# A change to a kernel

A Trainium2 kernel in raw Bass. Each change is traced through the code before it is run; then its result is given, and at the end why.

## The inputs

From the reference program:

~~~python
kernel_name = 'mk_cond_seq_d4_seqx_r4_11be6b'
~~~

The reference program's inputs, by name, type and shape:

~~~text
x: float32 [16, 256, 288]
cond_1152: float32 [16, 288]
L0_cond_P: float32 [288, 64]
L0_cond_W: float32 [2016, 288]
L0_cond_b: float32 [2016]
L1_cond_W_qkv: float32 [288, 864]
L1_cond_b_qkv: float32 [864]
L1_cond_W_proj: float32 [288, 288]
L1_cond_b_proj: float32 [288]
L1_cond_W_fc1: float32 [288, 1152]
L1_cond_b_fc1: float32 [1152]
L1_cond_W_fc2: float32 [1152, 288]
L1_cond_b_fc2: float32 [288]
L1_cond_W_ada: float32 [288, 1728]
L1_cond_b_ada: float32 [1728]
L2_cond_qkv_w: float32 [288, 864]
L2_cond_qkv_b: float32 [864]
L2_cond_out_w: float32 [288, 288]
L2_cond_out_b: float32 [288]
L2_cond_w1: float32 [288, 1152]
L2_cond_b1: float32 [1152]
L2_cond_w2: float32 [1152, 288]
L2_cond_b2: float32 [288]
L2_cond_ada_w: float32 [288, 1728]
L2_cond_ada_b: float32 [1728]
L3_cond_w_qkv: float32 [288, 864]
L3_cond_b_qkv: float32 [864]
L3_cond_w_proj: float32 [288, 288]
L3_cond_b_proj: float32 [288]
L3_cond_w_fc1: float32 [288, 1152]
L3_cond_b_fc1: float32 [1152]
L3_cond_w_fc2: float32 [1152, 288]
L3_cond_b_fc2: float32 [288]
L3_cond_w_ada: float32 [288, 1728]
L3_cond_b_ada: float32 [1728]
~~~

## The kernel

This version passes the check below. Parts that the changes do not touch are left out, as marked.

~~~python
from contextlib import ExitStack
import concourse.bass as bass
from concourse import mybir
F32 = mybir.dt.float32
F32R = mybir.dt.float32r
ALU = mybir.AluOpType
ACT = mybir.ActivationFunctionType
AX = mybir.AxisListType
P = 128
B, T, C = 16, 256, 288
R = 64
L = 3
H = 16
HD = C // H
KC, NCH = 96, 3
FF = 4 * C
NPAIR = B // 2
SQUARINGS = 8
EPS = 1e-6
MOD_KINDS = (0, 3, 1, 4)
STACK = KC + 2
STACK_LOW = slice(R, KC + 1)
MOD_WIDTH = 2 * P + KC
GATE_START = 4 * MOD_WIDTH
ADA = GATE_START + 2 * C
NG = H // 4
NF = FF // P
QK_ROWS, QK_TILES = 7 * HD, 5
PAIR = 2 * HD
V_START = QK_ROWS * QK_TILES
IN_COLS = V_START + C
QK_USES, UP_USES = 3, 5
PAIR_ROWS, SHIFTED_ROWS = 6 * HD, 6 * HD + 2
SCALE = float(HD) ** -0.5
TILES = 4
TILE_COLS = 2 * MOD_WIDTH
SKEW_COLS = 256
WIDE = 8
PHASES = R // WIDE + 1
ROWS = WIDE + 1
def rotation_setup(nc, dram, keep):
    return
def apply_rotation(nc, dram, keep):
    return
def prepare(nc, dram, keep, early):
    mods, ident = keep["mods"], keep["ident"]
    with ExitStack() as ctx:
        def sb(name, shape, dt=F32):
            return ctx.enter_context(nc.sbuf_tensor(name, shape, dt))
        def sem(name):
            return ctx.enter_context(nc.semaphore(f"{name}_early"))
        def psum(name, shape):
            return ctx.enter_context(nc.psum_tensor(name, shape, F32))
        GATE_PART = 2 * C // TILES
        ROW_COLS = MOD_WIDTH + GATE_PART
        XF = 2 * C
        BOTH = R + WIDE
        TOP, GRAM, ALL = slice(0, R), slice(R, P), slice(0, P)
        TOP_COLS, GRAM_COLS = slice(WIDE, BOTH), slice(0, R)
        cond = sb("cond", [KC, NCH, B])
        silu_c = sb("silu_c", [KC + 1, NCH, B])
        w_ada = sb("w_ada", [KC + 1, 2, NCH, ADA])
        g_rot = sb("rotations", [P, NPAIR, C])
        ef_all = sb("skew_ef", [P, NPAIR * 2 * R])
        v_rot = ef_all[:, :].rearrange("p (q c) -> p q c", c=SKEW_COLS)
        ef = ef_all[:, :].rearrange("p (n m c) -> p n m c", n=NPAIR, m=2)
        a_raw = sb("a_rows", [P, NPAIR, R])
        skew_mask = sb("skew_mask", [P, R])
        a_pos = sb("a_pos", [P, NPAIR, R])
        a_neg = sb("a_neg", [P, NPAIR, R])
        powers = sb("powers", [P, NPAIR, 2, R])
        odd = sb("odd", [P, NPAIR, R])
        even = sb("even", [P, NPAIR, R])
        mod_rows = sb("mod_rows", [P, L, ROW_COLS])
        one = sb("one", [P, 1])
        p_t = sb("p_t", [R, C])
        p_nat = sb("p_nat", [KC, NCH, R])
        unit = sb("unit", [P, BOTH])
        low = sb("low", [P, BOTH])
        mask = sb("mask", [P, BOTH, ROWS])
        eye = sb("eye", [P, WIDE * WIDE])
        block_ones = sb("block_ones", [P, P])
        both = sb("both", [P, 2 * R])
# ... lines 84 to 90 stand in the diff
        spread = sb("spread", [P, WIDE, WIDE])
# ... lines 92 to 98 stand in the diff
        inv_norm = sb("inv_norm", [R, 2, R])
        diag = sb("diag", [R, R])
        inv_beta = sb("inv_beta", [R, 1])
        c_low = sb("c_low", [R, R])
        c_mat = sb("c_mat", [R, R])
        c_t = sb("c_t", [R, 2, R])
        c_twice = sb("c_twice", [P, R])
        u_t = sb("u_t", [P, C])
        x_t = sb("x_t", [KC, 2, NCH, T])
        shared = sb("w_rot_x", [P, R * R * NCH])
        w_rot = [shared[0:KC + 1, n * 1024 * NCH:(n + 1) * 1024 * NCH].rearrange("k (c e) -> k c e", c=NCH) for n in range(4)]
        x_all = shared[:, 0:B * XF].rearrange("p (s t c) -> p s t c", s=B, t=2)
        z_all = shared[:, B * XF:B * XF + NPAIR * T].rearrange("p (n t) -> p n t", t=T)
        f_c = shared[:, B * XF + NPAIR * T:B * XF + NPAIR * (T + R)].rearrange("p (n c) -> p n c", c=R)
        chain_a = psum("chain_a", [P, 512])
        chain_b = psum("chain_b", [P, 512])
        ps_a = psum("ps_a", [P, 512])
        ps_b = psum("ps_b", [P, 512])
        ada_ps = psum("ada_ps", [P, 2, 512])
        xt_ps = psum("xt_ps", [P, 2, 512])
        s_cond = sem("s_cond")
        s_ident = sem("s_ident")
        s_unit = sem("s_unit")
        s_low = sem("s_low")
        s_skew_mask = sem("s_skew_mask")
        s_p = sem("s_p")
        s_p_t = sem("s_p_t")
        s_basis = sem("s_basis")
        s_wada = [sem(f"s_wada{l}") for l in range(L)]
        s_wrot = [sem(f"s_wrot{n}") for n in range(4)]
        s_x = [sem(f"s_x{n}") for n in range(3)]
        s_init = sem("s_init")
        s_fixed = sem("s_fixed")
        s_eye = sem("s_eye")
        s_table = sem("s_table")
        s_ready = sem("s_ready")
        s_twin = sem("s_twin")
        s_silu = sem("s_silu")
        s_skew_ps = sem("s_skew_ps")
        s_v = sem("s_v")
        s_v_st = [sem("s_v_st_sp"), sem("s_v_st_pool")]
        s_a_ld = [sem("s_a_ld_sp"), sem("s_a_ld_pool")]
        s_a_pos = sem("s_a_pos")
        s_a_neg = sem("s_a_neg")
        s_product = sem("s_product")
        s_power = sem("s_power")
        s_odd = sem("s_odd")
        s_even = sem("s_even")
        s_exp = sem("s_exp")
        s_square_ps = sem("s_square_ps")
        s_rows_ps = sem("s_rows_ps")
        s_rows = sem("s_rows")
        s_mods_ps = sem("s_mods_ps")
        s_mods = sem("s_mods")
        s_gates_st = sem("s_gates_st")
        s_xt_ps = sem("s_xt_ps")
        s_xt = sem("s_xt")
        s_z_ps = sem("s_z_ps")
        s_z = sem("s_z")
# ... lines 158 to 165 stand in the diff
        s_whole = sem("s_whole")
        s_whole_a = sem("s_whole_a")
        s_whole_b = sem("s_whole_b")
        s_whole_t = sem("s_whole_t")
        s_spread = sem("s_spread")
        s_eight = sem("s_eight")
        s_both_ps = sem("s_both_ps")
        s_tile = sem("s_tile")
        s_own = sem("s_own")
        s_both = sem("s_both")
        s_reset = sem("s_reset")
        s_norm = sem("s_norm")
        s_norm_col = sem("s_norm_col")
        s_diag = sem("s_diag")
        s_c_low = sem("s_c_low")
        s_c_mat = sem("s_c_mat")
        s_c_ps = sem("s_c_ps")
        s_c_t = sem("s_c_t")
        s_c_twice = sem("s_c_twice")
        s_u_ps = sem("s_u_ps")
        s_u = sem("s_u")
        s_fc_ps = sem("s_fc_ps")
        s_fc = sem("s_fc")
        s_g_ps = sem("s_g_ps")
        s_g = sem("s_g")
        s_d_ps = sem("s_d_ps")
        s_out = sem("s_out")
        block = ctx.enter_context(nc.Block())
        LAST = PHASES - 1
        FILLS = 4 * SQUARINGS
        GROUPS = ((0, 4), (4, 10), (10, B))
        SQUARES = {5: range(0, 8), 6: range(8, 17), 7: range(17, 26), 8: range(26, FILLS)}
        PAIRS = {2: (0,), 3: (1,), 4: (2, 3), 5: (4,), 6: (5,), 7: (6,), 8: (7,)}
        POWERS_AT = 3
        def x_group(s):
            return [n for n, (a, b) in enumerate(GROUPS) if a <= s < b][0]
        def pairs_of(f):
            return slice(2 * (f % 4), 2 * (f % 4) + 2)
        def halves_of(k):
            return GRAM if k == 0 else TOP if k == LAST else ALL
        def in_block(k):
            return slice(WIDE * k, WIDE * k + WIDE)
        a_view = dram["v_scratch"].rearrange("(n two) (i j) -> two i n j", two=2, i=R)
        def skew_store(engine, q, half):
            engine.wait_ge(s_v, q + 1)
            for i in (2 * half, 2 * half + 1):
                n = TILES * q + i
                engine.dma_start(dram["v_scratch"][:, n * SKEW_COLS:(n + 1) * SKEW_COLS],
                                 v_rot[32 * i:32 * i + B, q, :]).then_inc(s_v_st[half], 16)
        def skew_load(engine, q, half):
            for stored in s_v_st:
                engine.wait_ge(stored, 32 * (q + 1))
            rows = slice(R // 4 * q, R // 4 * (q + 1))
            engine.dma_start(a_raw[half * R + rows.start:half * R + rows.stop, :, :], a_view[half, rows]).then_inc(s_a_ld[half], 16)
        @block.sync
        def _(sp):
            sp.dma_start(p_nat[:, :, :], dram["p_nat"]).then_inc(s_p, 16)
            sp.dma_start(cond[:, :, :], dram["cond_t"]).then_inc(s_cond, 16)
            for n in range(4):
                part = slice(n * 1024, (n + 1) * 1024)
                sp.dma_start(w_rot[n][0:KC, :, :], dram["w_rot"][0:KC, :, part]).then_inc(s_wrot[n], 16)
                sp.dma_start(w_rot[n][KC:KC + 1, NCH - 1, :], dram["w_rot"][KC:KC + 1, NCH - 1, part]).then_inc(s_wrot[n], 16)
                if n == 0:
                    sp.dma_start(ident[:, :], dram["ident"]).then_inc(s_ident, 16)
                    sp.dma_start(both[TOP, TOP_COLS], dram["p_t"][:, 0:R]).then_inc(s_p_t, 16)
                    sp.dma_start(both[GRAM, R:2 * R], dram["ident"][0:R, 0:R]).then_inc(s_p_t, 16)
            sp.dma_start(skew_mask[:, :], dram["skew_mask"]).then_inc(s_skew_mask, 16)
            sp.dma_start(p_t[:, :], dram["p_t"]).then_inc(s_basis, 16)
            for q in range(4):
                skew_store(sp, q, 0)
# ... lines 236 to 259 left out
        def _(pool):
# ... lines 261 to 267 left out
            for n, h in enumerate((TOP, GRAM)):
# ... lines 269 to 279 left out
            G.tensor_scalar(rstd[:, 0, :], mean_var[:, :, 1], EPS, None, ALU.add).then_inc(early["s_pow"], 1)
# ... lines 281 to 283 left out
        def _(act):
            A = nc.scalar.activation
            for h, cols in ((GRAM, GRAM_COLS), (TOP, TOP_COLS)):
                act.dma_start(unit[h, cols], dram["ident"][0:R, 0:R]).then_inc(s_unit, 16)
                act.dma_start(low[h, cols], dram["lower"][:, 1, :]).then_inc(s_low, 16)
            act.wait_ge(s_low, 32)
            act.wait_ge(s_fixed, 1)
            act.wait_ge(s_init, 2)
            A(mask[:, :, WIDE], low[:, :], ACT.Copy).then_inc(s_ready, 1)
            act.wait_ge(s_eye, 2)
            act.wait_ge(s_unit, 32)
            def identity_part(k):
                A(tiles[:, k % 2, 0:WIDE, WIDE:2 * WIDE], eye[:, :].rearrange("p (r c) -> p r c", c=WIDE), ACT.Copy).then_inc(s_reset, 1)
                A(tiles[:, k % 2, WIDE, WIDE:2 * WIDE], unit[:, in_block(k)], ACT.Copy).then_inc(s_reset, 1)
            identity_part(0)
            identity_part(1)
            for n in range(2):
                A(whole[:, n, :], unit[:, :], ACT.Copy).then_inc(s_ready, 1)
            act.wait_ge(s_cond, 16)
            A(silu_c[0:KC, :, :], cond[:, :, :], ACT.Silu).then_inc(s_silu, 1)
            act.wait_ge(s_silu, 1)
            A(gram_norm[TOP, 0:1], unit[TOP, 0:1], ACT.Sqrt).then_inc(s_table, 1)
            for half in range(2):
                A(twin[:, half, :], unit[TOP, TOP_COLS], ACT.Copy).then_inc(s_twin, 1)
            def constant_stacks():
                k_stack, v_sb = early["k_stack"], early["v_sb"]
                act.wait_ge(s_init, 3)
                A(v_sb[:, :, :, :].rearrange("p k h d -> p (k h d)"), one[:, 0:1].to_broadcast([P, 2 * H * 32]), ACT.Copy)\
                    .then_inc(early["s_init"], 1)
                for u in (0, 4):
                    A(k_stack[:, u:u + 4, :, :].rearrange("p u n t -> p (u n t)"),
                      one[:, 0:1].to_broadcast([P, 8 * T]), ACT.Copy, scale=0.0).then_inc(early["s_kinit"], 1)
            def constant_rows():
                act.wait_ge(early["s_kinit"], 2)
                act.wait_ge(s_ident, 16)
                k_stack, rows = early["k_stack"], slice(P - 32, P)
                for par in range(2):
                    for u in (0, 4):
                        A(k_stack[rows, u:u + 4, par, :], one[rows, 0:1].unsqueeze(2).to_broadcast([32, 4, T]), ACT.Copy,
                          scale=ident[rows, PAIR_ROWS + par:PAIR_ROWS + par + 1]).then_inc(early["s_kinit"], 1)
            def high_weights(n):
                act.wait_ge(early["s_stage"][n], 16)
                for high, _, full in early["conversion"](n, slice(0, early["pieces"][n]["rows"])):
                    last = A(high, full, ACT.Copy)
                last.then_inc(early["s_v_high"], 2)
            def skew_out(q):
                act.wait_ge(s_skew_ps, q + 1)
                at = q // 2 * SKEW_COLS
                A(v_rot[:, q, :], ada_ps[:, q % 2, at:at + SKEW_COLS], ACT.Copy).then_inc(s_v, 1)
            def transposed_out(s):
                act.wait_ge(s_xt_ps, s + 1)
                if s >= 2:
                    act.wait_ge(s_z_ps, s // 2)
                A(x_t[:, s % 2, 0:2, :], xt_ps[0:KC, 0, :].rearrange("p (c t) -> p c t", t=T), ACT.Copy).then_inc(s_xt, 1)
                A(x_t[:, s % 2, 2, :], xt_ps[0:KC, 1, 0:T], ACT.Copy).then_inc(s_xt, 1)
            def in_space_out(n):
                act.wait_ge(s_z_ps, n + 1)
                A(z_all[:, n, :], xt_ps[:, 1, T:2 * T], ACT.Copy).then_inc(s_z, 1)
            def pair_out(n):
                transposed_out(2 * n)
                transposed_out(2 * n + 1)
                in_space_out(n)
            def powers_out(n):
                act.wait_ge(s_product, n + 1)
                A(powers[:, :, n, :], (ps_a, ps_b)[n][:, :].rearrange("p (n c) -> p n c", c=R), ACT.Copy).then_inc(s_power, 1)
            def mod_rows_out(l):
                act.wait_ge(s_rows_ps, l + 1)
                A(mod_rows[:, l, 0:MOD_WIDTH], ada_ps[:, 0, 0:MOD_WIDTH], ACT.Copy).then_inc(s_rows, 1)
                A(mod_rows[:, l, MOD_WIDTH:ROW_COLS], ada_ps[:, 1, 0:GATE_PART], ACT.Copy).then_inc(s_rows, 1)
            def mods_out(l):
                act.wait_ge(s_mods_ps, l + 1)
                out = ada_ps[:, 0, 0:NCH * P].rearrange("p (c k b) -> p k c b", c=NCH, b=32)
                here = slice(l * B, (l + 1) * B)
                for rows, c in ((slice(0, P), slice(0, 2)), (slice(0, KC), slice(2, 3))):
                    for k in range(4):
# ... lines 359 to 369 stand in the diff
            def both_out(k):
                act.wait_ge(s_own, k + 2)
                if k + 1 == LAST:
                    A(c_low[:, :], chain_b[GRAM, P + R:2 * P], ACT.Copy).then_inc(s_c_low, 1)
                    return
                A(both[TOP, TOP_COLS], chain_b[TOP, P + WIDE:P + BOTH], ACT.Copy).then_inc(s_both, 1)
                A(both[GRAM, :], chain_b[GRAM, P:2 * P], ACT.Copy).then_inc(s_both, 1)
            def reset(k):
                if k + 2 <= LAST:
                    A(whole[:, k % 2, in_block(k)], unit[:, in_block(k)], ACT.Copy).then_inc(s_ready, 1)
                    identity_part(k + 2)
            for k in range(PHASES):
                if k == 0:
                    constant_stacks()
                    skew_out(0)
                if k == 1:
                    constant_rows()
                    skew_out(1)
                    skew_out(2)
                    a, b = GROUPS[0]
                    act.dma_start(x_all[:, a:b, :, :], dram["x"][a:b].rearrange("s p t c -> p s t c")).then_inc(s_x[0], 16)
                if k == 2:
                    skew_out(3)
                if k == POWERS_AT:
                    powers_out(0)
                    powers_out(1)
                for n in PAIRS.get(k, ()):
                    pair_out(n)
                if k == 2:
                    act.wait_ge(s_a_pos, 1)
                    A(a_neg[:, :, :], a_pos[:, :, :], ACT.Copy, scale=-1.0).then_inc(s_a_neg, 1)
                if k in (6, 7, 8):
                    high_weights(k - 6)
                if k == LAST:
                    mod_rows_out(0)
                    mods_out(0)
                if k < LAST:
                    norms(k)
                    whole_t_out(k)
                    both_out(k)
                    reset(k)
            mod_rows_out(1)
            act.wait_ge(s_u_ps, 1)
            A(u_t[:, :], ps_b[:, 0:C], ACT.Copy).then_inc(s_u, 1)
            mods_out(1)
            for n in range(NPAIR):
                act.wait_ge(s_g_ps, n + 1)
                A(g_rot[:, n, :], xt_ps[:, n % 2, 0:C], ACT.Copy).then_inc(s_g, 1)
                if n == 4:
                    mod_rows_out(2)
                if n == 5:
                    mods_out(2)
        @block.tensor
        def _(pe):
            mm = nc.tensor.matmul
            pe.wait_ge(s_p, 16)
            for c in range(NCH):
                last = mm(ps_a[GRAM, GRAM_COLS], p_nat[:, c, :], p_nat[:, c, :], start=c == 0, stop=c == NCH - 1,
                          tile_position=(0, R))
            last.then_inc(s_gram_ps, 1)
            def halves(out, lhs, rhs):
                for h in (TOP, GRAM):
                    last = mm(out[h], lhs[h], rhs[h], start=True, stop=True, tile_position=(h.start, h.start))
                return last
            def transposed_whole(k, bank):
                for h, cols in ((TOP, TOP_COLS), (GRAM, GRAM_COLS)):
                    last = mm(bank[h, cols], whole[h, k % 2, cols], ident[h, h], start=True, stop=True,
                              tile_position=(h.start, h.start))
                return last
            def next_rows(k):
                pe.wait_ge(s_spread, k + 1)
                h = halves_of(k)
                mm(chain_a[h, P:P + R], block_ones[h, h], spread[h, :, :].rearrange("p r c -> p (r c)"), start=True, stop=True,
                   tile_position=(h.start, h.start)).then_inc(s_eight, 1)
            def change_phase(k):
# ... lines 445 to 451 left out
                mm(chain_b[TOP, P + WIDE:P + BOTH], whole_t[TOP, TOP_COLS], both[TOP, TOP_COLS], start=True, stop=True,
                   tile_position=(0, 0))
                mm(chain_b[GRAM, P:2 * P], whole_t[GRAM, GRAM_COLS], both[GRAM, :], start=True, stop=True,
# ... lines 455 to 535 left out
            for k in range(PHASES):
# ... lines 537 to 549 left out
                    product(ps_b, powers[:, :, 0, :], powers[:, :, 0, :])
                    high_powers()
                    transposed(2 * n + 1)
                    in_space(n)
                if k == POWERS_AT + 1:
                    pe.wait_ge(s_odd, 3)
                    product(ada_ps[:, 0, :], a_neg, odd)
                if k not in SQUARES and k != POWERS_AT:
                    for n in PAIRS.get(k, ()):
                        pair_in_space(n)
                for i, f in enumerate(SQUARES.get(k, ())):
                    square(f)
                    for n in PAIRS[k]:
                        if i == 1:
                            transposed(2 * n)
                        if i == 3:
                            transposed(2 * n + 1)
                        if i == 5:
                            in_space(n)
                if k == LAST:
                    modulation_rows(0)
                    modulation_columns(0)
                if k < LAST:
                    change_phase(k)
            pe.wait_ge(s_twin, 2)
            pe.wait_ge(s_c_mat, 1)
            mm(chain_a[TOP, 256:256 + P], c_mat[:, :], twin[:, :, :], start=True, stop=True).then_inc(s_c_ps, 1)
            mm(chain_b[:, 256:256 + R], twin[:, :, :], c_mat[:, :], start=True, stop=True).then_inc(s_c_ps, 1)
            modulation_rows(1)
            pe.wait_ge(s_c_t, 1)
            pe.wait_ge(s_basis, 16)
            pe.wait_ge(s_exp, 2 + FILLS)
            mm(ps_b[:, 0:C], c_t[:, :, :], p_t[:, :], start=True, stop=True).then_inc(s_u_ps, 1)
            pe.wait_ge(s_c_twice, 1)
            for n in range(NPAIR):
                last = halves(ps_a[:, n * R:(n + 1) * R], ef[:, n, 0, :], c_twice[:, :])
            last.then_inc(s_fc_ps, 1)
            modulation_columns(1)
            pe.wait_ge(s_u, 1)
            pe.wait_ge(s_fc, 1)
            pe.wait_ge(s_z, NPAIR)
            def rotation(n):
                if n >= 2:
                    pe.wait_ge(s_g, n - 1)
                halves(xt_ps[:, n % 2, 0:C], f_c[:, n, :], u_t[:, :]).then_inc(s_g_ps, 1)
            d_bank = (chain_a[:, 0:C], chain_b[:, 0:C], ps_a[:, 0:C], ps_b[:, 0:C])
            def difference(s, t):
                i, h = 2 * s + t, slice(s % 2 * R, (s % 2 + 1) * R)
                if i >= 4:
                    pe.wait_ge(s_out, i - 3)
                mm(d_bank[i % 4], z_all[h, s // 2, t * P:(t + 1) * P], g_rot[h, s // 2, :], start=True, stop=True)\
                    .then_inc(s_d_ps, 1)
            rotation(0)
            rotation(1)
            for n in range(NPAIR):
                if n + 2 < NPAIR:
                    rotation(n + 2)
                pe.wait_ge(s_g, n + 1)
                for s in (2 * n, 2 * n + 1):
                    for t in range(2):
                        difference(s, t)
                if n == 2:
                    modulation_rows(2)
                if n == 3:
                    modulation_columns(2)
        @block.vector
        def _(dve):
            V = nc.vector
            V.memset(low[TOP, 0:WIDE], 0.0)
            V.memset(low[GRAM, R:BOTH], 0.0).then_inc(s_init, 1)
# ... lines 620 to 632 stand in the diff
                            ps_a[GRAM, in_block(0)].unsqueeze(1).to_broadcast([R, WIDE, WIDE]), ALU.mult).then_inc(s_spread, 1)
            V.tensor_copy(tile(0)[GRAM, WIDE, 0:WIDE], ps_a[GRAM, in_block(0)]).then_inc(s_own, 1)
            V.tensor_copy(both[GRAM, GRAM_COLS], ps_a[GRAM, GRAM_COLS]).then_inc(s_start, 1)
            V.memset(silu_c[KC:KC + 1, :, :], 1.0)
            V.memset(ada_ps[:, :, :], 0.0).then_inc(s_init, 1)
            def blocks(bank):
                return bank[:, :].rearrange("p (n c) -> p n c", c=R)
            def high(n, m):
                return (ps_a, ps_b)[n][:, :].rearrange("p (n m c) -> p n m c", n=4, m=2)[:, :, m, :]
            def signed():
                dve.wait_ge(s_a_ld[0], 64)
                dve.wait_ge(s_a_ld[1], 64)
                dve.wait_ge(s_skew_mask, 16)
                V.tensor_tensor(a_pos[:, :, :], a_raw[:, :, :], skew_mask[:, :].unsqueeze(1).to_broadcast([P, NPAIR, R]),
                                ALU.mult).then_inc(s_a_pos, 1)
            def odd_low():
                dve.wait_ge(s_power, 2)
                V.scalar_tensor_tensor(out=odd[:, :, :], in0=powers[:, :, 0, :], scalar=20.0, in1=powers[:, :, 1, :],
                                       op0=ALU.mult, op1=ALU.add).then_inc(s_odd, 1)
            def even_low():
                V.scalar_tensor_tensor(out=even[:, :, :], in0=powers[:, :, 0, :], scalar=12.0, in1=powers[:, :, 1, :],
                                       op0=ALU.mult, op1=ALU.add).then_inc(s_even, 1)
            def odd_high(n):
                here = odd[:, 4 * n:4 * n + 4, :]
                dve.wait_ge(s_odd, 1)
                dve.wait_ge(s_product, 3 + n)
                V.scalar_tensor_tensor(out=here, in0=high(n, 0), scalar=1 / 42, in1=here, op0=ALU.mult, op1=ALU.add).then_inc(s_odd, 1)
            def even_sixth(n):
                here = even[:, 4 * n:4 * n + 4, :]
                dve.wait_ge(s_even, 1)
                dve.wait_ge(s_product, 3 + n)
                V.scalar_tensor_tensor(out=here, in0=high(n, 0), scalar=1 / 30, in1=here, op0=ALU.mult, op1=ALU.add).then_inc(s_even, 1)
            def even_eighth(n):
                here = even[:, 4 * n:4 * n + 4, :]
                dve.wait_ge(s_even, 2 + n)
                V.scalar_tensor_tensor(out=here, in0=high(n, 1), scalar=1 / 1680, in1=here, op0=ALU.mult, op1=ALU.add).then_inc(s_even, 1)
            def odd_part():
                dve.wait_ge(s_product, 5)
                V.scalar_tensor_tensor(out=odd[:, :, :], in0=ada_ps[:, 0, :].rearrange("p (n c) -> p n c", c=R), scalar=1 / 120,
                                       in1=a_pos[:, :, :], op0=ALU.mult, op1=ALU.add).then_inc(s_odd, 1)
            def exponential(m):
                dve.wait_ge(s_odd, 4)
                dve.wait_ge(s_even, 5)
                V.scalar_tensor_tensor(out=ef[:, :, m, :], in0=even[:, :, :], scalar=1 / 24, in1=odd[:, :, :],
                                       op0=ALU.mult, op1=(ALU.add, ALU.subtract)[m]).then_inc(s_exp, 1)
            def squared(f):
                dve.wait_ge(s_square_ps, f + 1)
                here = ef[:, pairs_of(f), :, :].rearrange("p n m c -> p (n m c)")
                V.scalar_tensor_tensor(out=here, in0=here, scalar=2.0, in1=(ps_a, ps_b)[f % 2][:, 0:256],
                                       op0=ALU.mult, op1=ALU.add).then_inc(s_exp, 1)
            def inverse_norms():
                dve.wait_ge(s_norm, 2 * LAST)
                V.reciprocal(inv_norm[:, 0, :], norm[TOP, TOP_COLS]).then_inc(s_diag, 1)
            def inverse_norms_diagonal():
                dve.wait_ge(s_diag, 1)
                V.tensor_tensor(inv_norm[:, 1, :], inv_norm[:, 0, :], unit[TOP, TOP_COLS], ALU.mult).then_inc(s_diag, 1)
            GAP_A, GAP_B = WIDE, WIDE + 1
            between = {(2, 6): (signed,), (3, 5): (odd_low,), (3, 6): (even_low,),
                       (3, GAP_A): (lambda: odd_high(0),), (3, GAP_B): (lambda: odd_high(1),),
                       (4, 0): (lambda: even_sixth(0),), (4, 1): (lambda: even_sixth(1),), (4, 2): (lambda: even_eighth(0),),
                       (4, 3): (lambda: even_eighth(1),), (4, 4): (odd_part,), (4, 5): (lambda: exponential(0),),
                       (4, 6): (lambda: exponential(1),)}
            places = [(5, i) for i in (*range(1, 7), GAP_A, GAP_B)]
            places += [(k, i) for k in (6, 7) for i in (*range(7), GAP_A, GAP_B)]
            places += [(8, i) for i in range(6)]
            DONE = len(places)
            def fill(k, i):
                for work in between.get((k, i), ()):
                    work()
                if (k, i) in places:
                    squared(places.index((k, i)))
            def tile_rows(k):
                h = halves_of(k)
                dve.wait_ge(s_eight, k + 1)
                V.tensor_copy(tile(k)[h, 0:WIDE, 0:WIDE], chain_a[h, P:P + R].rearrange("p (r c) -> p r c", c=WIDE)).then_inc(s_tile, 1)
            def tile_own(k):
                h = halves_of(k)
                dve.wait_ge(s_both_ps, k)
# ... lines 711 to 747 stand in the diff
                dve.wait_ge(s_step, 15 * k + 2 * i + 1)
                V.scalar_tensor_tensor(out=current[h, (i + 1) % 2, rows], in0=factor[h, rows, i], scalar=tile(k)[h, i, i + 1:i + 2],
                                       in1=tile(k)[h, rows, i + 1], op0=ALU.mult, op1=ALU.add).then_inc(s_next, 1)
            def outer_product(k, i):
                h, rows, n = halves_of(k), slice(i + 1, ROWS), WIDE - i
                width = h.stop - h.start
                V.tensor_tensor(outer[h, rows, :], factor[h, rows, i].unsqueeze(2).to_broadcast([width, n, WIDE]),
                                tile(k)[h, i, i + 1:i + 1 + WIDE].unsqueeze(1).to_broadcast([width, n, WIDE]), ALU.mult).then_inc(s_outer, 1)
            def whole_columns(k):
                h = halves_of(k)
                dve.wait_ge(s_step, 15 * k + 15)
                V.scalar_tensor_tensor(out=whole[h, k % 2, in_block(k)], in0=tile(k)[h, WIDE - 1, WIDE:2 * WIDE],
                                       scalar=factor[h, WIDE, WIDE - 1:WIDE], in1=tile(k)[h, WIDE, WIDE:2 * WIDE],
                                       op0=ALU.mult, op1=ALU.add).then_inc(s_whole, 1)
            def column_norms(k):
                dve.wait_ge(s_norm, 2 * k + 2)
                V.scalar_tensor_tensor(out=norm_col[TOP, (k + 1) % 2, :, :], in0=factor[GRAM, :, :], scalar=-1.0,
                                       in1=gram_norm[GRAM, :].unsqueeze(1).to_broadcast([R, ROWS, WIDE]),
                                       op0=ALU.mult, op1=ALU.mult).then_inc(s_norm_col, 1)
            def spread_rows(k):
                h = halves_of(k)
                width = h.stop - h.start
                dve.wait_ge(s_whole_a, k)
                if k >= 2:
                    dve.wait_ge(s_both, 2 * k - 2)
                V.tensor_tensor(spread[h, :, :], chain_a[h, in_block(k)].unsqueeze(2).to_broadcast([width, WIDE, WIDE]),
                                both[h, in_block(k)].unsqueeze(1).to_broadcast([width, WIDE, WIDE]), ALU.mult).then_inc(s_spread, 1)
            tile_rows(0)
            dve.wait_ge(s_ready, 1)
            for k in range(PHASES):
                dve.wait_ge(s_reset, 2 * k + 2)
# ... lines 779 to 785 stand in the diff
                        tile_own(k)
                    turned(k, i)
                    if i:
                        update(k, i - 1)
                    inverse_pivot(k, i)
                    factors(k, i)
                    if i < WIDE - 1:
                        next_column(k, i)
                        if (k, i) != (LAST, WIDE - 2):
                            outer_product(k, i)
                        fill(k, i)
                if k == LAST:
                    break
                dve.wait_ge(s_ready, 3 + max(k - 1, 0))
                whole_columns(k)
                fill(k, GAP_A)
                if k == 0:
                    dve.wait_ge(s_p_t, 32)
                    dve.wait_ge(s_start, 1)
                spread_rows(k + 1)
                column_norms(k)
                fill(k, GAP_B)
            inverse_norms()
            inverse_norms_diagonal()
            dve.wait_ge(s_sign, WIDE * PHASES)
            dve.wait_ge(s_diag, 2)
            V.scalar_tensor_tensor(out=diag[:, :], in0=sign[TOP, TOP_COLS], scalar=-1.0, in1=inv_norm[:, 1, :],
                                   op0=ALU.mult, op1=ALU.mult).then_inc(s_diag, 1)
            dve.wait_ge(s_diag, 3)
            V.tensor_reduce(out=inv_beta[:, :], in_=diag[:, :], axis=AX.X, op=ALU.add).then_inc(s_diag, 1)
            dve.wait_ge(s_diag, 4)
            dve.wait_ge(s_c_low, 1)
            V.tensor_scalar(c_mat[:, :], c_low[:, :], inv_beta[:, :], None, ALU.mult).then_inc(s_c_mat, 1)
            def low_weights(n):
                dve.wait_ge(early["s_v_high"], 2 * n + 2)
                for high, low_part, full in early["conversion"](n, early["pieces"][n]["low_rows"]):
                    last = V.tensor_tensor(low_part, full, high.bitcast(F32), ALU.subtract)
                last.then_inc(early["s_v_low"], 2)
            low_weights(0)
            dve.wait_ge(s_c_ps, 1)
            V.tensor_copy(c_t[:, :, :].rearrange("p n c -> p (n c)"), chain_a[TOP, 256:256 + P]).then_inc(s_c_t, 1)
            dve.wait_ge(s_c_ps, 2)
            V.tensor_copy(c_twice[:, :], chain_b[:, 256:256 + R]).then_inc(s_c_twice, 1)
            low_weights(1)
            dve.wait_ge(s_fc_ps, 1)
            V.tensor_copy(f_c[:, :, :].rearrange("p n c -> p (n c)"), ps_a[:, :]).then_inc(s_fc, 1)
            low_weights(2)
            d_bank = (chain_a[:, 0:C], chain_b[:, 0:C], ps_a[:, 0:C], ps_b[:, 0:C])
            x_in, stats, mean_var, rstd, x_hat = (early[n] for n in ("x_in", "stats", "mean_var", "rstd", "x_hat"))
            def rotated(s):
                for h in range(2):
                    i = 2 * s + h
                    out = x_all[:, s, h, :] if s else x_in[:, h, :]
                    dve.wait_ge(s_d_ps, i + 1)
                    V.tensor_tensor(out, d_bank[i % 4], x_all[:, s, h, :], ALU.add).then_inc(s_out, 1)
            rotated(0)
            rotated(1)
            dve.wait_ge(s_out, 2)
            for t in range(2):
                V.bn_stats(out=stats[:, t, :], in_=x_in[:, t, :]).then_inc(early["s_stats"], 1)
            rotated(2)
            dve.wait_ge(early["s_stats"], 2)
            for t in range(2):
                V.bn_aggr(out=mean_var[:, t, :], in_=stats[:, t, :]).then_inc(early["s_var"], 1)
            for s in range(3, 8):
                rotated(s)
            dve.wait_ge(early["s_var"], 2)
            dve.wait_ge(early["s_rstd"], 1)
            for t in range(2):
                for out, part in ((x_hat[:, t, 0:C], x_in[:, t, :]),
                                  (x_hat[:, t, C:MOD_WIDTH].rearrange("p (n c) -> p n c", n=2),
                                   x_in[:, t, 2 * P:C].unsqueeze(1).to_broadcast([P, 2, C - 2 * P]))):
                    V.tensor_scalar(out, part, mean_var[:, t, 0:1], rstd[:, 1, t:t + 1], ALU.subtract, ALU.mult)\
# ... lines 859 to 861 left out
def layers(nc, dram, keep):
    dram["sum_scratch"] = nc.dram_tensor("sum_scratch", (4, 2 * 512), F32, kind="Internal").ap()
    ident, mods = keep["ident"], keep["mods"]
    with ExitStack() as ctx:
        def sb(name, shape, dt=F32):
            return ctx.enter_context(nc.sbuf_tensor(name, shape, dt))
        def sem(name):
            return ctx.enter_context(nc.semaphore(name))
# ... lines 870 to 973 left out
        def conversion(n, rows, part=None):
# ... lines 975 to 1167 left out
        def _(pool):
# ... lines 1169 to 1173 left out
            def inverse_deviation(order, it):
                pool.wait_ge(s_var[order], 2 * it + 2)
                pool.sem_inc(s_tick[1], 1)
                nc.gpsimd.tensor_scalar(rstd[:, 0, :], mean_var[:, :, 1], EPS, None, ALU.add).then_inc(s_pow[order], 1)
# ... lines 1178 to 1216 left out
            def half_step(l, b):
# ... lines 1218 to 1239 left out
                for half in range(2):
                    pool.wait_ge(s_o, 2 * it + half + 1)
                    tt(o_full[:, half, :], o_full[:, half, :], inv_sum[:, half, :], ALU.mult).then_inc(s_o_norm, 1)
# ... lines 1243 to 1253 left out
            def add_attention(it):
                pool.wait_ge(s_xmid, 16 * it + 16)
                for t in range(2):
                    pool.wait_ge(s_proj_gated, 2 * it + t + 1 + PRE)
                    tt(x_one[:, t, :], x_mid[:, t, :], gated[:, t, :], ALU.add).then_inc(s_x_one, 1)
# ... lines 1259 to 1267 left out
            def add_mlp(it, t):
# ... lines 1269 to 1271 left out
                tt(x_out[:, t, :], x_one[:, t, :], gated[:, t, :], ALU.add).then_inc(s_x_out, 1)
# ... lines 1273 to 1283 left out
        def _(act):
# ... lines 1285 to 1299 left out
            def attention_modulate(it, chunks, a_before, m_before):
# ... lines 1301 to 1308 left out
                for c in chunks:
# ... lines 1310 to 1312 left out
                    for tile, done in ((h_full, s_h_a), (h_att[0], s_hhi_a)):
                        evict(tile[0:rows, c, :], bank[0:rows, (c % 2) * T:(c % 2 + 1) * T], ACT.Identity,
                              scale=mods[0:rows, 2, c, bass.ds(it, 1)], bias=mods[0:rows, 0, c, bass.ds(it, 1)])\
# ... lines 1316 to 1332 left out
            def negate_maxima(it):
                act.wait_ge(s_max_ps, it + 1 + PRE)
                act.wait_ge(s_neg_st, 32 * it + 16)
                evict(neg_max[:, :], att_ps[0:H, 0:T], ACT.Copy, scale=-1.0).then_inc(s_neg, 1)
# ... lines 1337 to 1339 left out
            def exponentials(it, u):
# ... lines 1341 to 1343 left out
                evict(probs[:, u % 4, :, :, :], scores[u % 2][:, :, :, :], ACT.Exp, scale=SCALE)\
# ... lines 1345 to 1681 left out
        def _(dve):
# ... lines 1683 to 1689 left out
            def norm(order, it, x_tile, ready, done):
# ... lines 1691 to 1698 left out
            def x_hats(order, it, x_tile, done):
                dve.wait_ge(s_var[order], 2 * it + 2)
                dve.wait_ge(s_rstd[order], it + 1)
                for t in range(2):
                    for out, part in ((x_hat[:, t, 0:C], x_tile[:, t, :]),
                                      (x_hat[:, t, C:MOD_WIDTH].rearrange("p (n c) -> p n c", n=2),
                                       x_tile[:, t, 2 * P:C].unsqueeze(1).to_broadcast([P, 2, C - 2 * P]))):
                        nc.vector.tensor_scalar(out, part, mean_var[:, t, 0:1], rstd[:, 1, t:t + 1],
                                                ALU.subtract, ALU.mult).then_inc(done, 1)
            def attention_norm(it):
# ... lines 1709 to 1711 left out
                norm(0, it, x_in, ready, s_xhat_a)
# ... lines 1713 to 1747 left out
            def inverse(it):
                dve.wait_ge(s_sum, 16 * it + 16)
                nc.vector.reciprocal(inv_few[:, :], sums[:, :]).then_inc(s_inv, 1)
            def normalise(it):
                dve.wait_ge(s_inv_ld, 64 * it + 64)
                dve.wait_ge(s_proj, 2 * it + PRE)
                for half in range(2):
                    tt(o_att[0][:, half, :], o_full[:, half, :], inv_sum[:, half, :], ALU.mult).then_inc(s_o, 1)
            def gate_projection(it):
                dve.wait_ge(s_gate_a, 16 * it + 16)
                for t in range(2):
                    dve.wait_ge(s_proj, 2 * it + t + 1 + PRE)
                    dve.wait_ge(s_x_out, 2 * it - 1 + t + PRE2)
                    tt(gated[:, t, :], token_bank[t][:, 0:C], gate_a[:, :], ALU.mult).then_inc(s_proj_gated, 1)
            def mlp_norm(it):
                norm(1, it, x_one, lambda t: dve.wait_ge(s_x_one, 2 * it + t + 1 + PRE), s_xhat_m)
            def mlp_modulate(it, h_before):
                dve.wait_ge(s_hlo_a, h_before)
                for c in range(NCH):
# ... lines 1767 to 1770 left out
                    nc.vector.tensor_scalar(h_full[0:rows, c, :], bank[0:rows, (c % 2) * T:(c % 2 + 1) * T],
                                            mods[0:rows, 3, c, bass.ds(it, 1)], mods[0:rows, 1, c, bass.ds(it, 1)],
                                            ALU.mult, ALU.add).then_inc(s_h_m, 1)
# ... lines 1774 to 1777 left out
            def gate_down(it, t):
# ... lines 1779 to 1781 left out
                tt(gated[:, t, :], token_bank[t][:, 0:C], gate_f[:, :], ALU.mult).then_inc(s_down_gated, 1)
# ... lines 1783 to 1914 left out
        def sb(name, shape):
            return ctx.enter_context(nc.sbuf_tensor(name, shape, F32))
# ... lines 1917 to 1938 left out
~~~

## The check

Each version is built for the chip and then run in the instruction-level simulator with its race detector on. The run must end, and the outputs must be finite and agree with the reference within bounds. A version can fail by a data race, a semaphore race, a deadlock, NaN or inf, wrong values, a read of memory that it has not written, or a refusal by the build. The simulator fills memory that was never written with NaN and refuses most reads of bytes that still belong to an earlier tile.

## Change 1, to the kernel above

~~~diff
--- before.py
+++ after.py
@@ -84,7 +84,7 @@
         tiles = sb("tiles", [P, 2, ROWS, 2 * WIDE])
         whole = sb("whole", [P, 2, BOTH])
         current = sb("current", [P, 2, ROWS])
-        turn = sb("turn", [P, 2, ROWS])
+        turn = sb("turn", [P, 2, WIDE * ROWS])
         factor = sb("factor", [P, ROWS, WIDE])
         outer = sb("outer", [P, ROWS, WIDE])
         norm_col = sb("norm_col", [P, 2, ROWS, WIDE])
@@ -92,7 +92,6 @@
         whole_t = sb("whole_t", [P, BOTH])
         recip = sb("recip", [P, 2])
         sign = sb("sign", [P, BOTH])
-        pivot = sb("pivot", [P, BOTH])
         norm = sb("norm", [P, BOTH])
         gram_norm = sb("gram_norm", [P, WIDE])
         twin = sb("twin", [R, 2, R])
@@ -158,8 +157,8 @@
         s_gram_ps = sem("s_gram_ps")
         s_start = sem("s_start")
         s_sign = sem("s_sign")
-        s_pivot = sem("s_pivot")
-        s_ratio = sem("s_ratio")
+        s_turn = sem("s_turn")
+        s_recip = sem("s_recip")
         s_step = sem("s_step")
         s_next = sem("s_next")
         s_outer = sem("s_outer")
@@ -359,11 +358,12 @@
                         A(mods[rows, k, c, here], out[rows, k, c, 0:B], ACT.Identity,
                           bias=one[rows, :] if k >= 2 else 0.0).then_inc(s_mods, 1)
             def norms(k):
-                act.wait_ge(s_pivot, WIDE * (k + 1))
-                A(norm[TOP, in_block(k + 1)], pivot[GRAM, in_block(k)], ACT.Sqrt, scale=0.5).then_inc(s_norm, 1)
+                act.wait_ge(s_turn, WIDE * (k + 1))
+                pivots = turn[GRAM, k % 2, 0:WIDE * ROWS:ROWS + 1]
                 if k >= 1:
                     act.wait_ge(s_norm_col, k)
-                A(gram_norm[GRAM, :], pivot[GRAM, in_block(k)], ACT.Sqrt, scale=0.5).then_inc(s_norm, 1)
+                A(gram_norm[GRAM, :], pivots, ACT.Sqrt, scale=0.5).then_inc(s_norm, 1)
+                A(norm[TOP, in_block(k + 1)], pivots, ACT.Sqrt, scale=0.5).then_inc(s_norm, 1)
             def whole_t_out(k):
                 act.wait_ge(s_whole_b, k + 1)
                 A(whole_t[:, :], chain_b[:, 0:BOTH], ACT.Copy).then_inc(s_whole_t, 1)
@@ -620,13 +620,13 @@
             V.memset(unit[TOP, 0:WIDE], 0.0)
             V.memset(unit[GRAM, R:BOTH], 0.0).then_inc(s_init, 1)
             V.memset(norm_col[:, :, :, :], 0.0)
-            V.memset(norm[GRAM, :], 0.0)
             V.memset(factor[:, :, :], 0.0)
             V.memset(one[:, :], 1.0)
             V.memset(chain_b[:, 0:BOTH], 0.0).then_inc(s_init, 1)
             def tile(k):
                 return tiles[:, k % 2, :, :]
             dve.wait_ge(s_init, 3)
+            V.memset(factor[GRAM, :, :].rearrange("p r c -> p (r c)")[:, 0:WIDE * WIDE:WIDE + 1], -1.0)
             dve.wait_ge(s_unit, 32)
             dve.wait_ge(s_gram_ps, 1)
             V.tensor_tensor(spread[GRAM, :, :], unit[GRAM, in_block(0)].unsqueeze(2).to_broadcast([R, WIDE, WIDE]),
@@ -711,37 +711,34 @@
                 V.tensor_copy(tile(k)[h, WIDE, 0:WIDE], chain_b[h, P + WIDE * k:P + WIDE * k + WIDE]).then_inc(s_own, 1)
             def column_of(k, i):
                 return tile(k)[:, :, 0] if i == 0 else current[:, i % 2, :]
-            def sign_and_pivot(k, i):
+            def sign_of(k, i):
                 n, h = WIDE * k + i, halves_of(k)
                 alpha = column_of(k, i)[h, i:i + 1]
                 dve.wait_ge(*((s_tile, k + 1) if i == 0 else (s_next, 7 * k + i)))
                 V.tensor_scalar(sign[h, n:n + 1], alpha, 0.0, 0.5, ALU.is_ge, ALU.subtract).then_inc(s_sign, 1)
-                if (k, i) == (LAST, WIDE - 1):
-                    return
-                if k and i == 0:
-                    dve.wait_ge(s_norm, 2 * k - 1)
-                dve.wait_ge(s_sign, n + 1)
-                V.scalar_tensor_tensor(out=pivot[h, n:n + 1], in0=alpha, scalar=sign[h, n:n + 1], in1=norm[h, n:n + 1],
-                                       op0=ALU.mult, op1=ALU.add).then_inc(s_pivot, 1)
             def update(k, i):
                 h, rows, cols = halves_of(k), slice(i + 1, ROWS), slice(i + 1, i + 1 + WIDE)
                 dve.wait_ge(s_outer, 7 * k + i + 1)
                 V.tensor_tensor(tile(k)[h, rows, cols], tile(k)[h, rows, cols], outer[h, rows, :], ALU.add).then_inc(s_step, 1)
+            def turned_rows(k, i, rows):
+                return turn[halves_of(k), k % 2, ROWS * i + rows.start:ROWS * i + rows.stop]
             def turned(k, i):
-                n, h, rows = WIDE * k + i, halves_of(k), slice(i + 1, ROWS)
+                n, h, rows = WIDE * k + i, halves_of(k), slice(i, ROWS)
                 if i == 0:
                     dve.wait_ge(s_own, k + 1)
                     dve.wait_ge(s_norm_col, k)
-                V.scalar_tensor_tensor(out=turn[h, i % 2, rows], in0=column_of(k, i)[h, rows], scalar=sign[h, n:n + 1],
-                                       in1=norm_col[h, k % 2, rows, i], op0=ALU.mult, op1=ALU.add).then_inc(s_ratio, 1)
+                    dve.wait_ge(s_norm, 2 * max(k - 1, 0))
+                dve.wait_ge(s_sign, n + 1)
+                V.scalar_tensor_tensor(out=turned_rows(k, i, rows), in0=column_of(k, i)[h, rows], scalar=sign[h, n:n + 1],
+                                       in1=norm_col[h, k % 2, rows, i], op0=ALU.mult, op1=ALU.add).then_inc(s_turn, 1)
             def inverse_pivot(k, i):
                 n, h = WIDE * k + i, halves_of(k)
-                dve.wait_ge(s_pivot, n + 1)
-                V.reciprocal(recip[h, i % 2:i % 2 + 1], pivot[h, n:n + 1]).then_inc(s_ratio, 1)
+                dve.wait_ge(s_turn, n + 1)
+                V.reciprocal(recip[h, i % 2:i % 2 + 1], turned_rows(k, i, slice(i, i + 1))).then_inc(s_recip, 1)
             def factors(k, i):
                 n, h, rows = WIDE * k + i, halves_of(k), slice(i + 1, ROWS)
-                dve.wait_ge(s_ratio, 2 * n + 2)
-                V.scalar_tensor_tensor(out=factor[h, rows, i], in0=turn[h, i % 2, rows], scalar=recip[h, i % 2:i % 2 + 1],
+                dve.wait_ge(s_recip, n + 1)
+                V.scalar_tensor_tensor(out=factor[h, rows, i], in0=turned_rows(k, i, rows), scalar=recip[h, i % 2:i % 2 + 1],
                                        in1=mask[h, n, rows], op0=ALU.mult, op1=ALU.mult).then_inc(s_step, 1)
             def next_column(k, i):
                 h, rows = halves_of(k), slice(i + 1, ROWS)
@@ -779,7 +776,7 @@
                 if k:
                     tile_rows(k)
                 for i in range(WIDE):
-                    sign_and_pivot(k, i)
+                    sign_of(k, i)
                     if (k, i) == (LAST, WIDE - 1):
                         break
                     if k and i == 0:
~~~

### Trace

1. Hunks in order.
 - `turn` grows from [P, 2, 9] to [P, 2, 72].
 - `pivot` [P, 72] goes.
 - Semaphores `s_pivot`, `s_ratio` become `s_turn`, `s_recip`.
 - ACT `norms(k)` waits on `s_turn`, reads a strided slice of `turn`, and writes `gram_norm` before `norm`.
 - The memset of `norm[GRAM, :]` goes; a memset of -1.0 on a strided slice of `factor[GRAM]` comes after the `s_init` 3 wait.
 - `sign_and_pivot` becomes `sign_of`, losing the pivot instruction and its `s_norm` wait; `turned` starts at row i, waits on `s_norm` and `s_sign`, and writes row i of slot k % 2; `inverse_pivot` and `factors` read from there.
 - The call in the loop is renamed.

2. Space. `turn` goes from 72 to 576 bytes per partition and `pivot` frees 288, so growth is 216 bytes. The tensors of `layers` are left out, so no total can be formed. Semaphore count is unchanged.

3. Indices. `turned_rows` covers `ROWS * i + rows.start` to `ROWS * i + rows.stop`: for i = 0, 0 to 9; i = 3, 30 to 36; i = 7, 70 to 72. The last ends at the buffer's end. The pivot sits at 9i + i = 10i. `turn[GRAM, k % 2, 0:WIDE * ROWS:ROWS + 1]` is 0:72:10, giving 0, 10, ..., 70: eight elements, matching `gram_norm` [.., 8] and `in_block(k + 1)`. The memset slice 0:64:9 gives 0, 9, ..., 63, which are (r, r) for r = 0 to 7 at width 8. Both strides stay along the free dimension, with partitions from dim 0.

4. Does the new pivot equal the old? Old: alpha * sign + norm[h, n]. New: column[i] * sign + norm_col[h, k % 2, i, i]. On GRAM, `norm_col` is zero from its memset, since `column_norms` writes only TOP; the old `norm[GRAM]` was zero too. On TOP in phase k+1, `norm_col[TOP, (k + 1) % 2, i, i]` is factor[GRAM, i, i] * -1 * gram_norm[GRAM, i] = (-1)(-1) gram_norm[i], and the old norm[TOP, in_block(k+1)] was the same Sqrt with scale 0.5. The values match.

5. Does the -1 survive? `factors` writes `factor[h, rows, i]` with rows from i+1, so it never touches (i, i). `outer_product` and `next_column` read rows i+1 and up, and `whole_columns` reads (8, 7). Only `column_norms` reads the diagonal. Entries above it stay 0 and give zero in `norm_col`, which `turned` does not read because its rows start at i.

6. Is the new memset ordered? The zeroing of `factor` precedes the `chain_b` memset, whose increment is the third of `s_init`, and the new memset stands after `dve.wait_ge(s_init, 3)`, so write-after-write is closed. The new memset carries no increment. Its first reader is `column_norms(0)`, behind `s_norm` >= 2. ACT raises that after `s_turn` >= 8, raised by DVE instructions behind the memset in the queue. The Trainium skill describes VectorE's queue as strict FIFO but warns that a same-engine read after write needs a semaphore; this path passes through later completions and one on ACT.

7. Same-engine dependences in one step. `sign_of` increments `s_sign` to n+1; `turned` waits on n+1 before using the sign as pointer scalar, replacing the wait lost with the pivot. `turned` increments `s_turn` to n+1; `inverse_pivot` waits for n+1 and reads index 10i. It increments `s_recip` to n+1; `factors` waits for n+1, having already passed the `s_turn` wait for its other input. Trips: n = 0 gives 1, 1, 1; k = 4, i = 3 gives 36 each; the last is k = 8, i = 6, n = 70, value 71. At n = 71 `sign_of` runs and the loop breaks, so `s_sign` ends at 72 as `WIDE * PHASES` needs.

8. Is row i of the column written? For i = 0, `tile_rows` fills rows 0 to 7 and `tile_own` row 8 (at k = 0 the `tensor_copy` from `ps_a` ahead of the loop does); `s_tile` k+1 and `s_own` k+1 are both waited on before the instruction of `turned`. For i >= 1, `next_column(k, i - 1)` writes `current[h, i % 2, i:9]`, which includes row i, and `s_next` 7k + i is waited on in `sign_of`.

9. Can `turn` be overwritten while ACT reads it? Slot k % 2 is refilled in phase k+2. `turned(k, 0)` waits on `s_norm` 2 * max(k - 1, 0): at k = 2 that is 2, the two instructions of `norms(0)`; at k = 5, 8, meaning `norms(3)`; at k = 8, 14, meaning `norms(6)`. That is exactly the previous user of the slot. Within a phase, each i has its own nine columns, so ACT's read of the diagonals after `s_turn` 8(k+1) meets no later write of that phase.

10. Does the dropped wait `s_norm` 2k-1 leave a read open? `norm` is no longer read in the loop. `turned(k, 0)` gets its values from `norm_col`, behind `s_norm_col` k, which `column_norms(k - 1)` raises after `s_norm` 2k. Closed more strongly than before.

11. ACT side. `gram_norm` is rewritten only after `s_norm_col` >= k, that is after `column_norms(k - 1)` read it. With the two activations swapped, `column_norms` still needs 2k + 2, both of them. `inverse_norms` waits for 16 and reads `norm[TOP, 8:72]`, filled by k = 0 to 7 at columns 8(k+1). The removed GRAM memset has no remaining printed reader.

12. Could a cycle appear? ACT in phase k needs `s_turn` 8(k+1), raised in DVE's phase k before `column_norms(k)`, and `s_norm_col` k from the phase before. DVE in phase k needs `norms(k - 2)`, which `column_norms(k - 1)` had already waited past. No new backward edge arises. `s_norm` rises only from ACT, `s_turn` and `s_recip` only from DVE, and all waits are on cumulative counts.

13. Weighing. No printed line still names `pivot`, `s_pivot` or `s_ratio`; some PE and Pool lines are left out and say nothing here. The riskiest new access is ACT's strided read of `turn` against the refill two phases later, closed by `dve.wait_ge(s_norm, 2 * max(k - 1, 0))`. The next is the diagonal of -1.0, closed by the rows of `factors` starting at i+1. The forecast is that the version passes.

Verdict before the run: it passes the check (chance of passing: 91 in 100).

### Result

The version passed the check.

## Why change 1 passed

A near version failed with a data race:

~~~text
RaceCondition: Single-core race (core 0)
WRITE(factor) without proper synchronization with prior op WRITE(factor) which is DVE instruction #6, but this WRITE is only synchronized with DVE instructions through #0.
Prior Instruction I-1400 : DVE Memset out=[dt.float32@factor_set:[[72, 128], [1, 72]]] mode=Const constant=0 
Current Instruction I-1401 : DVE Memset out=[dt.float32@factor_set+4608:[[72, 64], [9, 8]]] mode=Const constant=3212836864 
~~~

From that version to this one:

~~~diff
--- before.py
+++ after.py
@@ -622,5 +622,4 @@
             V.memset(norm_col[:, :, :, :], 0.0)
             V.memset(factor[:, :, :], 0.0)
-            V.memset(factor[GRAM, :, :].rearrange("p r c -> p (r c)")[:, 0:WIDE * WIDE:WIDE + 1], -1.0)
             V.memset(one[:, :], 1.0)
             V.memset(chain_b[:, 0:BOTH], 0.0).then_inc(s_init, 1)
@@ -628,4 +627,5 @@
                 return tiles[:, k % 2, :, :]
             dve.wait_ge(s_init, 3)
+            V.memset(factor[GRAM, :, :].rearrange("p r c -> p (r c)")[:, 0:WIDE * WIDE:WIDE + 1], -1.0)
             dve.wait_ge(s_unit, 32)
             dve.wait_ge(s_gram_ps, 1)
~~~

The place where the near version broke was the new constant diagonal. `V.memset(factor[:, :, :], 0.0)` zeroes all 72 columns on every partition, and the new memset writes -1.0 over eight of them (step 9) on the GRAM half. Both run on VectorE and touch the same bytes, so the second needs a completion of the first.

In the passing version the -1.0 memset stands after `dve.wait_ge(s_init, 3)`. The third increment comes from the `chain_b` memset, which follows the zeroing of `factor` on the same queue, so the wait covers that zeroing.

In the near version the -1.0 memset came directly after the zeroing, before any wait. The message names that pair: I-1400, constant 0 over `[1, 72]`, and I-1401, `[9, 8]` at `factor_set+4608`, constant 3212836864, the bit pattern of -1.0. I-1401 was synchronized only through DVE instruction #0, while the prior write was #6.

The rule is that two overlapping writes on VectorE need a wait or an explicit drain between them; queue order does not count.

The values hold because `factors` writes rows from `i + 1` only, so the diagonal stays -1.0, and `column_norms` turns it into +`gram_norm` for the next phase.

On a chip. No chip run of this version is shown, and a pass in the simulator leaves that open.

The trace in hindsight. The forecast was right. Step 6 decided the place where the near version failed: it put the zeroing of `factor` before the third `s_init` increment and the -1.0 memset after the wait. Steps 4 and 5 closed the value, and step 9 the refill of `turn`: at k = 2, 5 and 8 the wait is 2, 8 and 14, the counts that `s_norm` reaches with the second activation of `norms(0)`, `norms(3)` and `norms(6)`. Step 7's counts recompute: k = 4, i = 3 gives n = 35 and value 36; the last n = 70 gives 71. Steps 2 and 13 leave lines out of their tally: the space total, and PE and Pool uses of the removed names. The pass settles both for the build and simulator.

To carry over. When a change adds a second memset over part of a buffer that an earlier memset on the same engine already filled, check that a wait on a completion at or after the first write stands between the two.
